# A change to a kernel

A Trainium2 kernel in raw Bass. Each change is traced through the code before it is run; then its result is given, and at the end why.

## The inputs

The reference program's inputs, by name, type and shape:

~~~text
L0_attn_x: float32 [16, 256, 128]
L0_attn_W_qkv: float32 [128, 384]
L0_attn_ln_gamma: float32 [8]
L0_attn_ln_beta: float32 [8]
L0_attn_W_proj: float32 [128, 128]
L0_attn_b_proj: float32 [128]
L0_ffn_Wqkv: float32 [6, 128, 3072]
L0_ffn_q_scale: float32 [6, 64]
L0_ffn_k_scale: float32 [6, 64]
L0_ffn_Wo: float32 [6, 1024, 128]
L0_ffn_ln_g: float32 [6, 128]
L0_ffn_ln_b: float32 [6, 128]
L0_ffn_W1: float32 [6, 128, 682]
L0_ffn_b1: float32 [6, 682]
L0_ffn_W2: float32 [6, 341, 128]
L0_ffn_b2: float32 [6, 128]
~~~

## The kernel

This version passes the check below. Parts that the changes do not touch are left out, as marked.

~~~python
import numpy as np
import concourse.bass as bass
from concourse import mybir
from contextlib import ExitStack
F32 = mybir.dt.float32
F32R = mybir.dt.float32r
I32 = mybir.dt.int32
ALU = mybir.AluOpType
ACT = mybir.ActivationFunctionType
AX = mybir.AxisListType
P = 128
SEQS, LEN, DM = 16, 256, 128
TOKENS = SEQS * LEN
BLOCKS = LEN // P
TILES = TOKENS // P
W1N, H1, DH1 = 64, 16, 8
DEPTH, HEADS, DH, WIN = 6, 16, 64, 32
INNER = HEADS * DH
PAIRS = HEADS // 2
OH = 4
OBATCHES = HEADS // OH
UNIT = 512
UH = UNIT // DH
NQK = 2 * INNER // UNIT
NV = INNER // UNIT
KEYS1 = P + WIN
SW = P + KEYS1
QK_SCALE = 8.0
LN_EPS = 1e-5
HID = int(DM * 4 * 2 / 3)
HTILE = [(0, 128), (128, 128), (256, HID - 256)]
GROUP = 2 * LEN
GROUPS = TOKENS // GROUP
NEG = 3.0e38
LN_IN_SCALE = 65536.0
HALF_LOG = 5.545177444479562
# ... lines 37 to 59 left out
def build(nc, x_in, w_first, wqkv, wo, qkscale, fw1, fw2, vectors, c_rot, c_small, out):
    ctx = ExitStack()
    with ctx:
        def sb(name, shape, dt=F32):
            return ctx.enter_context(nc.sbuf_tensor(name, shape, dt))
        def sem(name):
            return ctx.enter_context(nc.semaphore(name))
# ... lines 67 to 90 left out
        qk = sb("qk", [P, BLOCKS * NQK, UNIT])
# ... lines 92 to 97 left out
        V = sb("V", [P, 2, BLOCKS, INNER])
        NP_ = 4
        SM = sb("SM", [P, 2, SW])
# ... lines 101 to 103 left out
        ZP = P - WIN
        Pr = sb("Pr", [P, NP_, P + ZP + KEYS1])
        NT_ = 4
        PT = sb("PT", [P, NT_, SW])
# ... lines 108 to 110 left out
        banks = [ctx.enter_context(nc.psum_tensor(f"bank{i}", [P, 512], F32)) for i in range(8)]
        QB, TB, SB, PB, OB = banks[0:2], banks[2], banks[3:5], banks[5:7], banks[7]
        COUNTS = {
# ... lines 114 to 159 left out
        S = {n: sem(n) for n in (*COUNTS, "phase", "loaded", "attn_loaded", "ffn_loaded", "stored", "lane0", "lane1", "lane2", "lane3", "prep", "prep_ffn", "w1_ready", "o_copied", "o_t", "o_sum", "zeroed", "waited")}
        class Pass:
            def __init__(self, e, value, offset=0, known=None):
                self.e, self.value, self.offset = e, value, offset
                self.known = {} if known is None else known
            def __add__(self, n):
                return Pass(self.e, self.value, self.offset + n, self.known)
            def times(self, per):
                if per not in self.known:
                    self.known[per] = self.e.snap(self.value * per)
                return self.known[per]
        def wait(e, name, g, k):
            per, ahead = COUNTS[name]
            e.wait_ge(S[name], g.times(per) + (g.offset * per + ahead + k))
        def apart(e):
            e.sem_inc(S["waited"], 1)
        def give_ahead(e):
            for n, (_, ahead) in COUNTS.items():
                if ahead:
                    e.sem_inc(S[n], ahead)
            for n in ("lane0", "lane1", "lane2", "lane3", "o_t", "o_sum"):
                e.sem_inc(S[n], 1)
            e.sem_inc(S["phase"], PHASE_AHEAD)
        ENGINES = 4
        MEETINGS = 3
        PHASE_AHEAD = ENGINES + 1
        def meet(e, number):
            e.drain().then_inc(S["phase"], 1)
            e.wait_ge(S["phase"], number * ENGINES + PHASE_AHEAD)
            apart(e)
        block = ctx.enter_context(nc.Block())
        LANES = 4
# ... lines 192 to 195 left out
        WIDE = H1 * W1N
# ... lines 197 to 202 left out
        def bc(ap, n, inner):
            return ap.rearrange("p (n o) -> p n o", o=1).broadcast_to([P, n, inner])
        def rep(ap, n, inner):
            return ap.rearrange("p (o d) -> p o d", o=1).broadcast_to([P, n, inner])
        def h3(ap, d):
            return ap.rearrange("p (n d) -> p n d", d=d)
        V_ = nc.vector
        T_ = nc.tensor
        A_ = nc.scalar
        def mm(out, lhsT, rhs, start=True, stop=True, **k):
            return T_.matmul(out, lhsT, rhs, start=start, stop=stop, **k)
        def tr(out, in_, idn=None):
            return T_.transpose(out, in_, ident if idn is None else idn)
        stats_steps = []
        def lane_steps(lane):
# ... lines 218 to 220 left out
            A_KX = large[:, 0:2 * WIDE].rearrange("p (w k) -> p w k", w=2)
            A_S = large[:, 2 * WIDE:3 * WIDE]
            A_PT = A_S
            A_P = large[:, 3 * WIDE:4 * WIDE]
            A_xn, A_xnT = A_P[:, 0:P], A_P[:, P:2 * P]
            A_qk, A_qk2, A_sq = (A_P[:, 2 * P * k:2 * P * (k + 1)] for k in (1, 2, 3))
            A_V = small_[:, 0:2 * P]
# ... lines 228 to 232 left out
            rsum1, rden1 = st[:, 112:128], st[:, 128:144]
            def layernorm_steps(src, dst):
                two = (lambda i: V_.bn_stats(st6, src(i)), lambda i: V_.bn_aggr(mv, st6))
                stats_steps.extend(two)
# ... lines 237 to 243 left out
            def rsqrt_steps(v, tmp, y):
                return [
                    ("act", lambda i: nc.scalar.activation(tmp, v, ACT.Ln, scale=LN_IN_SCALE)),
                    ("act", lambda i: nc.scalar.activation(y, tmp, ACT.Exp, scale=-0.5, bias=vec_half[:, 0:1])),
                    ("dve", lambda i: nc.vector.scalar_tensor_tensor(tmp, v, -0.5, y, ALU.mult, ALU.mult)),
                    ("dve", lambda i: nc.vector.tensor_tensor(tmp, tmp, y, ALU.mult)),
                    ("dve", lambda i: nc.vector.scalar_tensor_tensor(y, tmp, 1.5, y, ALU.add, ALU.mult)),
                ]
            def project_qkv(i):
                mm(bank_a[:, 0:2 * P], A_xnT, A_w[:, 0:2 * P])
                for w in range(2):
                    last = mm(bank_b[:, w * P:(w + 1) * P], A_twice[:, w * P:(w + 1) * P], A_w[:, 2 * P:3 * P])
                return last
            def scores1(i):
                for w in range(2):
                    for half in range(2):
                        last = mm(pair[half][w * W1N:(w + 1) * W1N, :], A_qT[:, w * W1N:(w + 1) * W1N],
                                  A_KX[:, w, half * 512:(half + 1) * 512])
                return last
            def transpose_p(half):
                def f(i):
                    for t in range(4):
                        last = tr(pair[half][:, t * P:(t + 1) * P], A_P[:, (4 * half + t) * P:(4 * half + t + 1) * P])
                    return last
                return f
            def pv1(i):
                for t in range(8):
                    for w in range(2):
                        last = mm(bank_a[w * W1N:(w + 1) * W1N, t * 16:(t + 1) * 16],
                                  A_PT[:, t * P + w * W1N:t * P + (w + 1) * W1N],
                                  A_V[:, w * P + t * 16:w * P + (t + 1) * 16])
                return last
            n32 = 2 * H1
            s = []
            s += layernorm_steps(lambda i: X1[:, i, :], A_xn)
            s.append(("pe", lambda i: tr(bank_b[:, 0:P], A_xn)))
            s.append(("act", lambda i: A_.activation(A_xnT, bank_b[:, 0:P], ACT.Copy)))
            s.append(("act", lambda i: A_.activation(
                A_twice.rearrange("p (w r t) -> p w r t", w=2, r=2),
                bank_b[:, 0:P].rearrange("p (w o t) -> p w o t", w=2, o=1).broadcast_to([P, 2, 2, W1N]), ACT.Copy)))
            s.append(("pe", project_qkv))
            s.append(("dve", lambda i: V_.tensor_tensor(h3(A_V, P), h3(bank_b[:, 0:2 * P], P), rep(parity, 2, P), ALU.mult)))
            s.append(("dve", lambda i: V_.tensor_reduce(mean, h3(bank_a[:, 0:2 * P], DH1), axis=AX.X, op=ALU.add)))
            s.append(("dve", lambda i: V_.tensor_scalar(mean, mean, 1.0 / DH1, None, ALU.mult)))
            s.append(("dve", lambda i: V_.tensor_tensor(h3(A_qk, DH1), h3(bank_a[:, 0:2 * P], DH1), bc(mean, n32, DH1), ALU.subtract)))
            s.append(("dve", lambda i: V_.tensor_tensor(A_sq, A_qk, A_qk, ALU.mult)))
# ... lines 290 to 294 left out
            s.append(("dve", lambda i: V_.tensor_tensor(h3(A_qk2, DH1), h3(A_qk, DH1), rep(A_gb[:, DH1:2 * DH1], n32, DH1), ALU.add)))
            s.append(("pe", lambda i: (tr(bank_b[:, 0:P], A_qk2[:, 0:P]), tr(bank_a[:, 0:P], A_qk2[:, P:2 * P]))[1]))
            s.append(("act", lambda i: A_.activation(A_qT, bank_b[:, 0:P], ACT.Copy)))
            for w in range(2):
                s.append(("dve", lambda i, w=w: V_.tensor_tensor(
                    h3(A_KX[:, w, :], W1N), rep(bank_a[:, w * W1N:(w + 1) * W1N], H1, W1N), bc(head_mask, H1, W1N), ALU.mult)))
            s.append(("pe", scores1))
            for half in range(2):
                hh = slice(half * 8, half * 8 + 8)
                s.append(("dve", lambda i, half=half, hh=hh: V_.tensor_reduce(rsum1[:, hh], h3(pair[half][:, :], W1N), axis=AX.X, op=ALU.max)))
            for half in range(2):
                hh = slice(half * 8, half * 8 + 8)
                s.append(("dve", lambda i, half=half, hh=hh: V_.tensor_tensor(
                    h3(A_S[:, half * 512:(half + 1) * 512], W1N), h3(pair[half][:, :], W1N), bc(rsum1[:, hh], 8, W1N), ALU.subtract)))
            s.append(("act", lambda i: A_.activation(A_P, A_S, ACT.Exp)))
            s.append(("dve", lambda i: V_.tensor_reduce(rsum1, h3(A_P, W1N), axis=AX.X, op=ALU.add)))
            s.append(("dve", lambda i: V_.reciprocal(rden1, rsum1)))
            for half in range(2):
                s.append(("pe", transpose_p(half)))
                s.append(("act", lambda i, half=half: A_.activation(A_PT[:, half * 512:(half + 1) * 512], pair[half][:, :], ACT.Copy)))
            s.append(("pe", pv1))
            s.append(("dve", lambda i: V_.tensor_tensor(h3(A_o, DH1), h3(bank_a[:, 0:P], DH1), bc(rden1, H1, DH1), ALU.mult)))
            s.append(("pe", lambda i: tr(bank_b[:, 0:P], A_o)))
            s.append(("act", lambda i: A_.activation(A_oT, bank_b[:, 0:P], ACT.Copy)))
            s.append(("pe", lambda i: mm(bank_a[:, 0:P], A_oT, A_wp)))
            s.append(("dve", lambda i: V_.tensor_tensor(A_xn, X1[:, i, :], A_bp, ALU.add)))
            s.append(("dve", lambda i: V_.tensor_tensor(X1[:, i, :], bank_a[:, 0:P], A_xn, ALU.add)))
            s += layernorm_steps(lambda i: X1[:, i, :], A_z)
            s.append(("pe", lambda i: tr(bank_b[:, 0:P], A_z)))
            s.append(("act", lambda i: A_.activation(xT[:, bass.ds(i * P, P)], bank_b[:, 0:P], ACT.Copy)))
            return s
        def stage1(e, who):
            lanes = [lane_steps(lane) for lane in range(LANES)]
            n = len(lanes[0])
            with e.Fori(0, TILES // LANES) as i:
                tile = [e.snap(i * LANES + lane) for lane in range(LANES)]
                for k in range(n):
                    for lane, steps in enumerate(lanes):
                        engine, step = steps[k]
                        if engine == who:
                            e.wait_ge(S[f"lane{lane}"], i * n + (k + 1))
                            if step in stats_steps:
                                apart(e)
                            step(tile[lane]).then_inc(S[f"lane{lane}"], 1)
        QUNITS = [(b, u) for b in range(BLOCKS) for u in range(NQK)]
        VUNITS = [(b, v) for b in range(BLOCKS) for v in range(NV)]
        NQ = len(QUNITS)
        ORDER = {0: ("q", 0), 1: ("q", 1), 3: ("q", 2), 4: ("q", 3), 5: ("v", 0), 6: ("q", 4), 7: ("q", 5),
                 8: ("v", 1), 9: ("q", 6), 10: ("q", 7), 11: ("v", 2), 12: ("v", 3)}
        UNITS = list(ORDER.values())
        SEED_STEP = {5: 0, 11: 1}
        NEWTON_STEP = {6: 0, 12: 1}
        SCALE_STEP = {6: (0, 1), 7: (2, 3), 12: (4, 5), 13: (6, 7)}
        T_STEP = {9: (0,), 10: (1,), 11: (2,), 12: (3,), 13: (4,), 14: (5,), 15: (6, 7)}
        T_SIDE = (5, 7)
        SPLIT_STEP = 13
        STEPS = HEADS
        EXP_LAG, T_LAG, KEEP_LAG, PV_LAG = 1, 2, 3, 4
        busy = [n for n in ORDER if ORDER[n][0] == "q"]
        KEPT = {"act": [h for h in range(HEADS) if (h + KEEP_LAG) % STEPS in busy],
                "dve": [h for h in range(HEADS) if (h + KEEP_LAG) % STEPS not in busy]}
        def wait_kept(e, g, h):
            for who, heads in KEPT.items():
                if h % HEADS in heads:
                    wait(e, "pT_" + who, g, heads.index(h % HEADS) + 1 - (len(heads) if h < 0 else 0))
        def keep(e, n, g, who, copy):
            h = n - KEEP_LAG
            if 0 <= h < HEADS and h in KEPT[who]:
                wait(e, "pT_done", g, h + 1)
                wait(e, "pv_done", g, h + 1 - NT_)
                copy(PT[:, h % NT_, :], PB[h % 2][:, 0:SW]).then_inc(S["pT_" + who], 1)
        O_STEP = {OH * k + OH - 1 + PV_LAG + 1: k for k in range(OBATCHES)}
        OT_STEP = {n + 2: k for n, k in O_STEP.items()}
        Y_STEP = {STEPS + 7: (0, 1, 2, 3), STEPS + 8: (4, 5, 6, 7)}
        X_STEP = STEPS + 8
        O_IN_PASS = sum(n < STEPS for n in OT_STEP)
        TB_USES = []
        for n in range(STEPS):
            TB_USES += [("last o", OT_STEP[m]) for m in (n + STEPS,) if m in OT_STEP]
            TB_USES += [("y", 0) for m in (n + STEPS,) if m == min(Y_STEP)]
            TB_USES += [("qk", j) for j in T_STEP.get(n, ()) if j not in T_SIDE]
            TB_USES += [("o", OT_STEP[m]) for m in (n,) if m in OT_STEP]
        def tb_free(e, use, g, y, b, a):
            for kind, i in reversed(TB_USES[:TB_USES.index(use)]):
                if kind == "last o" and y:
                    return wait(e, "oT_kept", g + -1, i + 1)
                if kind == "y" and y:
                    return wait(e, "x_updated", g + -1, 1)
                if kind == "qk" and a:
                    return wait(e, "qkT_kept", g + 1, i + 1)
                if kind == "o" and b:
                    return wait(e, "oT_kept", g, i + 1)
            if b:
                wait(e, "qkT_kept", g, NQ)
            elif y:
                wait(e, "oT_kept", g + -1, O_IN_PASS)
        G_ = nc.gpsimd
        def t_bank(j):
            return QB[1] if j in T_SIDE else TB
        def a_pe(e, n, g, p, flags):
            if n == 0:
                wait(e, "xs_ready", g, 1)
            if n in ORDER:
                kind, i = ORDER[n]
                m = UNITS.index((kind, i))
                back = 0 if m >= 2 else 1
                bkind, bi = UNITS[m - 2]
                if bkind == "q":
                    wait(e, "rotated", g, bi + 1 - back * NQ)
                else:
                    wait(e, "v_kept", g, bi + 1 - back * len(VUNITS))
                if m == 1:
                    wait(e, "qkT_kept", g, 0)
                b, u = QUNITS[i] if kind == "q" else (VUNITS[i][0], NQK + VUNITS[i][1])
                high, low = (x[:, p, b * P:(b + 1) * P] for x in (xs_h, xs_l))
                cols = slice(u * UNIT, (u + 1) * UNIT)
                bank = QB[m % 2]
                mm(bank[:, :], high, wq_h[:, cols], True, False)
                mm(bank[:, :], low, wq_h[:, cols], False, False)
                mm(bank[:, :], high, wq_l[:, cols], False, True).then_inc(S["qkv_done"], 1)
            for j in T_STEP.get(n, ()):
                wait(e, "qk_scaled", g, j + 1)
                if j in T_SIDE:
                    wait(e, "v_kept", g, len(VUNITS))
                    wait(e, "qkT_kept", g, j - 1)
                else:
                    tb_free(e, ("qk", j), g + -1, *flags)
                for t in range(4):
                    last = tr(t_bank(j)[:, t * P:(t + 1) * P], qk[:, j, t * P:(t + 1) * P])
                last.then_inc(S["qkT_done"], 1)
        def a_act(e, n, g, p):
            if n in ORDER:
                kind, i = ORDER[n]
                m = UNITS.index((kind, i))
                wait(e, "qkv_done", g, m + 1)
                if kind == "q":
                    wait(e, "summed", g, i - 1)
                    A_.activation(sq[:, i % 2, :], QB[m % 2][:, :], ACT.Square).then_inc(S["squared"], 1)
                else:
                    b, v = VUNITS[i]
                    A_.activation(V[:, p, b, v * UNIT:(v + 1) * UNIT], QB[m % 2][:, :],
                                  ACT.Copy).then_inc(S["v_kept"], 1)
            if n in SEED_STEP:
                b = SEED_STEP[n]
                wait(e, "guarded", g, b + 1)
                wait(e, "normed", g, b)
                A_.activation(rnt[:, :], ss[:, b, :], ACT.Ln, scale=LN_IN_SCALE).then_inc(S["ln_done"], 1)
                wait(e, "ln_done", g, b + 1)
                A_.activation(rn0[:, :], rnt[:, :], ACT.Exp, scale=-0.5,
                              bias=vec_half[:, 0:1]).then_inc(S["seeded"], 1)
            for j in T_STEP.get(n, ()):
                b, u = QUNITS[j]
                wait(e, "qkT_done", g, j + 1)
                dst = (qT if u < NQK // 2 else kT)[:, p, (u % 2) * 4:(u % 2) * 4 + 4, b * P:(b + 1) * P]
                A_.activation(dst, t_bank(j)[:, :].rearrange("p (t c) -> p t c", t=4),
                              ACT.Copy).then_inc(S["qkT_kept"], 1)
        def a_dve(e, n, g, p):
            if n in ORDER and ORDER[n][0] == "q":
                i = ORDER[n][1]
                m = UNITS.index(ORDER[n])
                b, u = QUNITS[i]
                kind = 0 if u < NQK // 2 else 2
                bank = QB[m % 2]
                wait(e, "squared", g, i + 1)
                wait(e, "qk_added", g, i - 1)
                V_.tensor_tensor(h3(tc[:, i % 2, :], DH), h3(bank[:, :], DH), rep(tab[:, kind, b, :], UH, DH), ALU.mult)
                halves = dict(a=2, c=DH // 2)
                swapped = bank[:, :].rearrange("p (h a c) -> p h a c", **halves)[:, :, ::-1, :]
                sines = tab[:, kind + 1, b, :].rearrange("p (o a c) -> p o a c", o=1, a=2).broadcast_to([P, UH, 2, DH // 2])
                V_.tensor_tensor(ts[:, i % 2, :].rearrange("p (h a c) -> p h a c", **halves),
                                 swapped, sines, ALU.mult).then_inc(S["rotated"], 1)
                V_.tensor_reduce(ss[:, b, u * UH:(u + 1) * UH], h3(sq[:, i % 2, :], DH), axis=AX.X,
                                 op=ALU.add).then_inc(S["summed"], 1)
                if u == NQK - 1:
                    wait(e, "summed", g, i + 1)
                    V_.tensor_scalar(ss[:, b, :], ss[:, b, :], 1e-24, None, ALU.max).then_inc(S["guarded"], 1)
            if n in NEWTON_STEP:
                b = NEWTON_STEP[n]
                wait(e, "seeded", g, b + 1)
                V_.scalar_tensor_tensor(rnt[:, :], ss[:, b, :], -0.5, rn0[:, :], ALU.mult,
                                        ALU.mult).then_inc(S["newton"], 1)
                wait(e, "newton", g, 2 * b + 1)
                V_.tensor_tensor(rnt[:, :], rnt[:, :], rn0[:, :], ALU.mult).then_inc(S["newton"], 1)
                wait(e, "newton", g, 2 * b + 2)
                wait(e, "qk_scaled", g, 4 * b + 4 - NQ)
                V_.scalar_tensor_tensor(rn[:, b, :], rnt[:, :], 1.5, rn0[:, :], ALU.add,
                                        ALU.mult).then_inc(S["normed"], 1)
        def a_pool(e, n, g):
            if n in ORDER and ORDER[n][0] == "q":
                i = ORDER[n][1]
                wait(e, "rotated", g, i + 1)
                wait(e, "qkT_done", g, i + 1 - NQ)
                G_.tensor_tensor(qk[:, i, :], tc[:, i % 2, :], ts[:, i % 2, :], ALU.add).then_inc(S["qk_added"], 1)
            for j in SCALE_STEP.get(n, ()):
                b, u = QUNITS[j]
                wait(e, "normed", g, b + 1)
                wait(e, "qk_added", g, j + 1)
                G_.tensor_tensor(h3(qk[:, j, :], DH), h3(qk[:, j, :], DH),
                                 bc(rn[:, b, u * UH:(u + 1) * UH], UH, DH), ALU.mult).then_inc(S["qk_scaled"], 1)
        def b_pe(e, n, g, p):
            if n < HEADS:
                r = (n % 2) * DH
                if n == 0:
                    wait(e, "qkT_kept", g, NQ)
                    wait(e, "v_kept", g, len(VUNITS))
                wait(e, "masked", g, n - 1)
                q, k = qT[r:r + DH, p, n // 2, :], kT[r:r + DH, p, n // 2, :]
                mm(SB[n % 2][:, 0:P], q[:, 0:P], k[:, 0:P])
                mm(SB[n % 2][:, P:SW], q[:, P:LEN], k[:, P - WIN:LEN]).then_inc(S["s_done"], 1)
        def b_pe_late(e, n, g, p, flags):
            h = n - T_LAG
            if 0 <= h < HEADS:
                wait(e, "exp_done", g, h + 1)
                wait_kept(e, g, h - 2)
                pr, bank = Pr[:, h % NP_, :], PB[h % 2]
                tr(bank[:, 0:P], pr[:, 0:P])
                tr(bank[:, P:KEYS1], pr[0:WIN, P:2 * P], ident[0:WIN, 0:WIN])
                tr(bank[:, KEYS1:SW], pr[:, 2 * P:3 * P]).then_inc(S["pT_done"], 1)
            h = n - PV_LAG
            if 0 <= h < HEADS:
                wait_kept(e, g, h)
                if h % OH == 0:
                    wait(e, "o_read", g, h // OH)
                v = [V[:, p, b, h * DH:(h + 1) * DH] for b in range(BLOCKS)]
                pt = PT[:, h % NT_, :]
                out = [OB[:, (b * OH + h % OH) * DH:(b * OH + h % OH + 1) * DH] for b in range(BLOCKS)]
                mm(out[0], pt[:, 0:P], v[0])
                mm(out[1], pt[:, KEYS1:SW], v[1], True, False, skip_group_check=True)
                mm(out[1][0:WIN, :], pt[:, P:KEYS1], v[0], False, True,
                   skip_group_check=True).then_inc(S["pv_done"], 1)
            if n in OT_STEP:
                k = OT_STEP[n]
                wait(e, "o_divided", g, k + 1)
                if n < STEPS:
                    tb_free(e, ("o", k), g, *flags)
                else:
                    tb_free(e, ("last o", k), g + 1, *flags)
                for j in range(OH // 2):
                    for b in range(BLOCKS):
                        last = tr(TB[:, j * LEN + b * P:j * LEN + (b + 1) * P], osb[:, b, j * P:(j + 1) * P])
                last.then_inc(S["oT_done"], 1)
            for j in Y_STEP.get(n, ()):
                if j == 0:
                    wait(e, "oT_kept", g, OBATCHES)
                last = mm(TB[:, 0:LEN], wo_sb[:, j, :], oT[:, j, :], j == 0, j == PAIRS - 1, skip_group_check=True)
                if j == PAIRS - 1:
                    last.then_inc(S["y_done"], 1)
        def b_dve(e, n, g, at):
            if n < HEADS:
                wait(e, "s_done", g, n + 1)
                wait(e, "exp_done", g, n - 1)
                apart(e)
                for b, (lo, hi) in enumerate(((0, P), (P, SW))):
                    last = V_.tensor_tensor_reduce(
                        out=SM[:, n % 2, lo:hi], in0=SB[n % 2][:, lo:hi], in1=mask[:, lo:hi], scale=1.0,
                        scalar=NEG, op0=ALU.add, op1=ALU.min, accum_out=nmax[:, n, b:b + 1])
                last.then_inc(S["masked"], 1)
            keep(e, n, g, "dve", V_.tensor_copy)
            if n in O_STEP:
                k = O_STEP[n]
                heads = slice(k * OH, (k + 1) * OH)
                wait(e, "exp_done", g, (k + 1) * OH)
                wait(e, "o_divided", g, k - 3)
                V_.reciprocal(rden[:, :, heads], rsum[:, :, heads]).then_inc(S["recip_done"], 1)
            if n == X_STEP:
                wait(e, "y_done", g, 1)
                V_.tensor_tensor(xT[:, bass.ds(at, LEN)], TB[:, 0:LEN], xT[:, bass.ds(at, LEN)],
                                 ALU.add).then_inc(S["x_updated"], 1)
        def b_act(e, n, g):
            h = n - EXP_LAG
            if 0 <= h < HEADS:
                wait(e, "masked", g, h + 1)
                wait(e, "pT_done", g, h + 1 - NP_)
                pr = Pr[:, h % NP_, :]
                A_.activation(pr[:, 0:P], SM[:, h % 2, 0:P], ACT.Exp, scale=-1.0, bias=nmax[:, h, 0:1],
                              accum_out=rsum[:, 0, h:h + 1])
                A_.activation(pr[:, P + ZP:], SM[:, h % 2, P:SW], ACT.Exp, scale=-1.0, bias=nmax[:, h, 1:2],
                              accum_out=rsum[:, 1, h:h + 1]).then_inc(S["exp_done"], 1)
            keep(e, n, g, "act", lambda out, in_: A_.activation(out, in_, ACT.Copy))
        def b_act_late(e, n, g):
            if n in OT_STEP:
                k = OT_STEP[n]
                wait(e, "oT_done", g, k + 1)
                wait(e, "y_done", g, 0)
                A_.activation(oT[:, k * OH // 2:(k + 1) * OH // 2, :].rearrange("p j t -> p (j t)"), TB[:, :],
                              ACT.Copy).then_inc(S["oT_kept"], 1)
        def o_act(e, n, g):
            if n in O_STEP:
                k = O_STEP[n]
                wait(e, "pv_done", g, (k + 1) * OH)
                wait(e, "o_divided", g, k)
                A_.activation(oraw[:, :, :].rearrange("p b h -> p (b h)"), OB[:, :], ACT.Copy).then_inc(S["o_read"], 1)
        def o_pool(e, n, g):
            if n in O_STEP:
                k = O_STEP[n]
                heads = slice(k * OH, (k + 1) * OH)
                wait(e, "recip_done", g, k + 1)
                wait(e, "o_read", g, k + 1)
                wait(e, "oT_done", g, k)
                G_.tensor_tensor(osb[:, :, :].rearrange("p b (h d) -> p b h d", d=DH),
                                 oraw[:, :, :].rearrange("p b (h d) -> p b h d", d=DH),
                                 rden[:, :, heads].rearrange("p b (h o) -> p b h o", o=1)
                                 .broadcast_to([P, BLOCKS, OH, DH]), ALU.mult).then_inc(S["o_divided"], 1)
        def split_act(e, g, p, at):
            wait(e, "qkv_done", g, -12)
            A_.activation(xs_h[0:64, p, :], xT[0:64, bass.ds(at, LEN)], ACT.Copy).then_inc(S["xs_hi"], 1)
            A_.activation(xs_h[64:P, p, 1:LEN], xT[64:P, bass.ds(at, LEN - 1)], ACT.Copy).then_inc(S["xs_hi"], 1)
        def split_dve(e, g, p, at):
            wait(e, "xs_hi", g, 2)
            V_.tensor_tensor(xs_l[0:64, p, :], xT[0:64, bass.ds(at, LEN)],
                             xs_h[0:64, p, :].bitcast(F32), ALU.subtract)
            V_.tensor_tensor(xs_l[64:P, p, 1:LEN], xT[64:P, bass.ds(at, LEN - 1)],
                             xs_h[64:P, p, 1:LEN].bitcast(F32), ALU.subtract).then_inc(S["xs_ready"], 1)
        def pass_pe(e, g, p, at, y, b, a, x):
            flags = (y, b, a)
            for n in range(STEPS):
                if b:
                    b_pe(e, n, g, p)
                if y:
                    b_pe_late(e, n + STEPS, g + -1, 1 - p, flags)
                if a:
                    a_pe(e, n, g + 1, 1 - p, flags)
                if b:
                    b_pe_late(e, n, g, p, flags)
        def pass_act(e, g, p, at, y, b, a, x):
            for n in range(STEPS):
                if y:
                    b_act(e, n + STEPS, g + -1)
                    o_act(e, n + STEPS, g + -1)
                if b:
                    o_act(e, n, g)
                    b_act(e, n, g)
                if a:
                    a_act(e, n, g + 1, 1 - p)
                if x and n == SPLIT_STEP:
                    split_act(e, g + 2, p, at + 2 * LEN)
                if y:
                    b_act_late(e, n + STEPS, g + -1)
                if b:
                    b_act_late(e, n, g)
        def pass_dve(e, g, p, at, y, b, a, x):
            for n in range(STEPS):
                if y:
                    b_dve(e, n + STEPS, g + -1, at - LEN)
                if b:
                    b_dve(e, n, g, at)
                if a:
                    a_dve(e, n, g + 1, 1 - p)
                if x and n == SPLIT_STEP:
                    split_dve(e, g + 2, p, at + 2 * LEN)
        def pass_pool(e, g, p, at, y, b, a, x):
            for n in range(STEPS):
                if y:
                    o_pool(e, n + STEPS, g + -1)
                if b:
                    o_pool(e, n, g)
                if a:
                    a_pool(e, n, g + 1)
        def attention(e, layer, one_pass, split):
            first = Pass(e, e.snap(layer * SEQS))
            if split:
                split(e, first, 0, 0)
            one_pass(e, first + -1, 1, -LEN, False, False, True, True)
            one_pass(e, first, 0, 0, False, True, True, True)
            with e.Fori(0, SEQS // 2 - 2) as i:
                g = Pass(e, e.snap(layer * SEQS + i * 2))
                at = e.snap(i * (2 * LEN))
                one_pass(e, g + 1, 1, at + LEN, True, True, True, True)
                one_pass(e, g + 2, 0, at + 2 * LEN, True, True, True, True)
            for n in range(SEQS - 3, SEQS + 1):
                one_pass(e, first + n, n % 2, n * LEN, True, n < SEQS, n < SEQS - 1, n < SEQS - 2)
        FT1, FT2, FY, FW = banks[0:2], banks[0], banks[1], banks[2:8]
        NT = GROUP // P
        xf = qk[:, 0:2, :]
        tok = flat(V[:, :, :, :])
        xn = oT[:, 0:4, :].rearrange("p (s j) t -> p s (j t)", s=2)
        xnf = qk[:, 2:4, :]
        f_h, f_l = (x[:, 0:2 * GROUP].rearrange("p (s t) -> p s t", s=2) for x in (wq_h, wq_l))
        gate = qk[:, 4:7, :]
        hid = [[sq[:, 0, :], sq[:, 1, :], tc[:, 0, :]], [tc[:, 1, :], ts[:, 1, :], qk[:, 7, :]]]
        f_st = ts[:, 0, 0:6 * TILES]
        f_mv = ts[:, 0, 192:192 + 2 * TILES].rearrange("p (t c) -> p t c", c=2)
        f_v, f_y, f_t, f_i = (ts[:, 0, 256 + TILES * k:256 + TILES * (k + 1)] for k in range(4))
        F_ORDER = [(j, k) for j in range(3) for k in (1, 0)]
        def f_shift_dve(e, g, i, p):
            at = i * GROUP
            wait(e, "f_t1", g, -1)
            two = dict(a=2, c=LEN)
            V_.tensor_copy(xf[0:64, p, :], xT[0:64, at:at + GROUP])
            V_.tensor_copy(xf[64:P, p, :].rearrange("p (a c) -> p a c", **two)[:, :, 1:],
                           xT[64:P, at:at + GROUP].rearrange("p (a c) -> p a c", **two)[:, :, 0:LEN - 1]
                           ).then_inc(S["f_shifted"], 1)
        def f_rows_pe(e, g, i, p):
            wait(e, "f_shifted", g, 1)
            wait(e, "f_tok", g, -1)
            for t in range(NT):
                last = tr(FT1[p][:, t * P:(t + 1) * P], xf[:, p, t * P:(t + 1) * P])
            last.then_inc(S["f_t1"], 1)
        def f_rows_act(e, g, i, p):
            wait(e, "f_t1", g, 1)
            A_.activation(tok[:, i * GROUP:(i + 1) * GROUP], FT1[p][:, :], ACT.Copy).then_inc(S["f_tok"], 1)
        def f_rows_dve(e, g, i, p):
            if i == 0:
# ... lines 698 to 705 left out
        def f_deviation_dve(e, layer):
# ... lines 707 to 712 left out
            def chain(ins):
                nonlocal n
                n += 1
                ins.then_inc(S["f_chain"], 1)
                wait(e, "f_chain", g, n)
            chain(last)
            chain(V_.tensor_scalar(f_v, f_mv[:, :, 1], LN_EPS, None, ALU.add))
            chain(V_.tensor_scalar(f_i.bitcast(I32), f_v.bitcast(I32), 1, None, ALU.logical_shift_right))
            chain(V_.tensor_scalar(f_y.bitcast(I32), f_i.bitcast(I32), -1.0, 1597463007.0, ALU.mult, ALU.add))
            for _ in range(3):
# ... lines 723 to 726 left out
        def f_norm_dve(e, g, i, p):
            wait(e, "f_t2", g, -1)
            for t in range(NT):
                row = i * NT + t
                at = tok[:, (i * NT + t) * P:(i * NT + t + 1) * P]
                last = V_.tensor_scalar(xn[:, p, t * P:(t + 1) * P], at, f_mv[:, row, 0:1], f_y[:, row:row + 1],
                                        ALU.subtract, ALU.mult)
            last.then_inc(S["f_normed"], 1)
        def f_t2_pe(e, g, i, p):
            wait(e, "f_normed", g, 1)
            wait(e, "f_xn", g, 0)
            for t in range(NT):
                last = tr(FT2[:, t * P:(t + 1) * P], xn[:, p, t * P:(t + 1) * P])
            last.then_inc(S["f_t2"], 1)
        def f_scale_act(e, g, i, p):
            wait(e, "f_t2", g, 1)
            wait(e, "f_split", g, -1)
            A_.activation(xnf[:, p, :], FT2[:, :], ACT.Identity, scale=vec[:, 0:1],
                          bias=vec[:, 1:2]).then_inc(S["f_xn"], 1)
            wait(e, "f_xn", g, 1)
            wait(e, "f_w1", g, -6)
            A_.activation(f_h[:, p, :], xnf[:, p, :], ACT.Copy).then_inc(S["f_hi"], 1)
        def f_split_pool(e, g, i, p):
            wait(e, "f_hi", g, 1)
            G_.tensor_tensor(f_l[:, p, :], xnf[:, p, :], f_h[:, p, :].bitcast(F32),
                             ALU.subtract).then_inc(S["f_split"], 1)
        def f_w1_pe(e, g, i, p):
            h, l = f_h[:, p, :], f_l[:, p, :]
            wait(e, "f_split", g, 1)
            for m, (j, k) in enumerate(F_ORDER):
                lo, size = HTILE[j]
                wait(e, "f_gelu" if k else "f_gated", g, j - 2)
                c = slice(k * HID + lo, k * HID + lo + size)
                mm(FW[m][0:size, :], w1_h[:, c], h, True, False)
                mm(FW[m][0:size, :], w1_l[:, c], h, False, False)
                mm(FW[m][0:size, :], w1_h[:, c], l, False, True).then_inc(S["f_w1"], 1)
        def f_gelu_act(e, g, i, p):
            for j, (lo, size) in enumerate(HTILE):
                wait(e, "f_w1", g, 2 * j + 1)
                wait(e, "f_gated", g, j - 2)
                A_.activation(gate[0:size, j, :], FW[2 * j][0:size, :], ACT.Gelu,
                              bias=vec[0:size, 5 + j:6 + j]).then_inc(S["f_gelu"], 1)
        def f_gate_dve(e, g, i, p):
            for j, (lo, size) in enumerate(HTILE):
                wait(e, "f_w1", g, 2 * j + 2)
                wait(e, "f_gelu", g, j + 1)
                if j == 0:
                    wait(e, "f_w2", g, -1)
                V_.scalar_tensor_tensor(hid[p][j][0:size, :], FW[2 * j + 1][0:size, :], vec[0:size, 2 + j:3 + j],
                                        gate[0:size, j, :], ALU.add, ALU.mult).then_inc(S["f_gated"], 1)
        def f_w2_pe(e, g, i, p):
            wait(e, "f_x", g, 0)
            for j, (lo, size) in enumerate(HTILE):
                wait(e, "f_gated", g, j + 1)
                last = mm(FY[:, :], w2_sb[0:size, j, :], hid[p][j][0:size, :], j == 0, j == 2)
            last.then_inc(S["f_w2"], 1)
        def f_x_dve(e, g, i, p):
            at = i * GROUP
            wait(e, "f_w2", g, 1)
            V_.scalar_tensor_tensor(xT[:, at:at + GROUP], FY[:, :], vec[:, 8:9], xT[:, at:at + GROUP],
                                    ALU.add, ALU.add).then_inc(S["f_x"], 1)
        F_PASS = {"pe": ((f_t2_pe, 1), (f_w1_pe, 0), (f_w2_pe, -1)),
                  "act": ((f_scale_act, 1), (f_gelu_act, 0)),
                  "dve": ((f_norm_dve, 2), (f_gate_dve, 0), (f_x_dve, -1)),
                  "pool": ((f_split_pool, 1),)}
        def feed_forward(e, layer, who):
            rows = {"pe": f_rows_pe, "act": f_rows_act, "dve": f_rows_dve}.get(who)
            first = Pass(e, e.snap(layer * GROUPS))
            if who == "act":
                prepare_ffn_act(e, layer)
            if who == "dve":
                for p in range(2):
                    V_.memset(xf[64:P, p, :].rearrange("p (a c) -> p a c", a=2)[:, :, 0:1], 0.0)
            if rows:
                for i in range(GROUPS):
                    rows(e, first + i, i, i % 2)
            if who == "dve":
                f_deviation_dve(e, layer)
            if who == "pool":
                prepare_ffn_pool(e, layer)
            if who == "pe":
                e.wait_ge(S["w1_ready"], layer + 1)
            for n in range(-2, GROUPS + 1):
                for stage, ahead in F_PASS[who]:
                    i = n + ahead
                    if 0 <= i < GROUPS:
                        stage(e, first + i, i, i % 2)
        C3 = 3 * INNER
        CA = C3 // 2
        def prepare_act(e, layer):
            A_.preload_act_table_set("natural_log_exp_and_others")
            e.wait_ge(S["attn_loaded"], layer * 48 + 48)
            A_.activation(wq_h[:, 0:CA], wq_raw[:, 0:CA], ACT.Copy).then_inc(S["prep"], 1)
            A_.activation(wq_h[:, CA:], wq_raw[:, CA:], ACT.Copy).then_inc(S["prep"], 1)
        def prepare_dve(e, layer):
            for x in (xs_h, xs_l):
                V_.memset(x[64:P, :, 0:1].bitcast(F32), 0.0)
# ... lines 824 to 831 left out
            V_.tensor_tensor(wq_l[:, 0:CA], wq_raw[:, 0:CA], wq_h[:, 0:CA].bitcast(F32), ALU.subtract)
        def prepare_pool(e, layer):
            e.wait_ge(S["prep"], layer * 2 + 2)
            G_.tensor_tensor(wq_l[:, CA:], wq_raw[:, CA:], wq_h[:, CA:].bitcast(F32), ALU.subtract)
        def prepare_ffn_act(e, layer):
            e.wait_ge(S["ffn_loaded"], layer * 48 + 48)
            A_.activation(w1_h[:, :], w1_raw[:, :], ACT.Copy).then_inc(S["prep_ffn"], 1)
        def prepare_ffn_pool(e, layer):
            e.wait_ge(S["prep_ffn"], layer + 1)
            G_.tensor_tensor(w1_l[:, :], w1_raw[:, :], w1_h[:, :].bitcast(F32), ALU.subtract).then_inc(S["w1_ready"], 1)
        o_in = qk[:, 0, :]
        o_out = qk[:, 1:3, :]
        def finish(e, who):
            with e.Fori(0, GROUPS) as i:
                if who == "act":
                    e.wait_ge(S["o_t"], i + 1)
                    A_.activation(o_in, xT[:, bass.ds(i * GROUP, GROUP)], ACT.Copy).then_inc(S["o_copied"], 1)
                if who == "pe":
                    e.wait_ge(S["o_copied"], i + 1)
                    e.wait_ge(S["o_sum"], i + 1)
                    for t in range(NT):
                        last = tr(FT1[0][:, t * P:(t + 1) * P], o_in[:, t * P:(t + 1) * P])
                    last.then_inc(S["o_t"], 1)
                if who == "dve":
                    e.wait_ge(S["o_t"], i + 2)
                    V_.tensor_tensor(X1[:, bass.ds(i * NT, NT), :], X1[:, bass.ds(i * NT, NT), :],
                                     h3(FT1[0][:, :], P), ALU.add).then_inc(S["o_sum"], 1)
        def program(e, who, one_pass, split, prepare):
            stage1(e, who)
            meet(e, 1)
            with e.Fori(0, DEPTH) as layer:
                if prepare:
                    prepare(e, layer)
                meet(e, layer * MEETINGS + 2)
                attention(e, layer, one_pass, split)
                meet(e, layer * MEETINGS + 3)
                feed_forward(e, layer, who)
                meet(e, layer * MEETINGS + 4)
            finish(e, who)
        @block.sync
        def _(sp):
            for dst, src in ((X1[:, :, :], x_in.rearrange("(t p) d -> p t d", p=P)), (small[:, :], c_small),
                             (w1_raw[:, 0:w_first.shape[1]], w_first),
                             (rot[:, :, :, :].rearrange("p a b c -> p (a b c)"), c_rot)):
                sp.dma_start(dst, src).then_inc(S["loaded"], 16)
            with sp.Fori(0, DEPTH) as layer:
                sp.wait_ge(S["phase"], layer * (MEETINGS * ENGINES) + (3 - MEETINGS) * ENGINES + PHASE_AHEAD)
                sp.dma_start(wq_raw[:, :], wqkv[layer, :, :]).then_inc(S["attn_loaded"], 16)
                sp.dma_start(wo_sb[:, :, :].rearrange("p a b -> p (a b)"), wo[layer, :, :]).then_inc(S["attn_loaded"], 16)
                sp.dma_start(qks[:, :, :].rearrange("p a b -> p (a b)"), qkscale[layer, :, :]).then_inc(S["attn_loaded"], 16)
                sp.wait_ge(S["phase"], layer * (MEETINGS * ENGINES) + ENGINES + PHASE_AHEAD)
                sp.dma_start(w1_raw[:, :], fw1[layer, :, :]).then_inc(S["ffn_loaded"], 16)
                sp.dma_start(w2_sb[:, :, :].rearrange("p a b -> p (a b)"), fw2[layer, :, :]).then_inc(S["ffn_loaded"], 16)
                sp.dma_start(vec[:, :], vectors[layer, :, :]).then_inc(S["ffn_loaded"], 16)
            o = out.rearrange("(t p) d -> p t d", p=P)
            for i in range(GROUPS):
                sp.wait_ge(S["o_sum"], i + 2)
                sp.dma_start(o[:, i * NT:(i + 1) * NT, :], X1[:, i * NT:(i + 1) * NT, :]).then_inc(S["stored"], 16)
            sp.wait_ge(S["stored"], 16 * GROUPS)
        @block.gpsimd
        def _(pool):
            give_ahead(pool)
            G_.memset(Pr[:, :, :], 0.0).then_inc(S["zeroed"], 1)
            G_.memset(vec_half[:, :], HALF_LOG).then_inc(S["zeroed"], 1)
            program(pool, "pool", pass_pool, None, prepare_pool)
        @block.scalar
        def _(act):
            act.wait_ge(S["loaded"], 64)
            act.wait_ge(S["zeroed"], 2)
            A_.preload_act_table_set("natural_log_exp_and_others")
            program(act, "act", pass_act, split_act, prepare_act)
        @block.vector
        def _(dve):
            dve.wait_ge(S["loaded"], 64)
            program(dve, "dve", pass_dve, split_dve, prepare_dve)
        @block.tensor
        def _(pe):
            pe.wait_ge(S["loaded"], 64)
            program(pe, "pe", pass_pe, None, None)
def kernel(L0_attn_x, L0_attn_W_qkv, L0_attn_ln_gamma, L0_attn_ln_beta, L0_attn_W_proj, L0_attn_b_proj, L0_ffn_Wqkv,
           L0_ffn_q_scale, L0_ffn_k_scale, L0_ffn_Wo, L0_ffn_ln_g, L0_ffn_ln_b, L0_ffn_W1, L0_ffn_b1, L0_ffn_W2,
           L0_ffn_b2):
    import concourse.bacc as bacc
    from concourse.bass_utils import run_bass_kernel_spmd
    a = lambda x: np.ascontiguousarray(x)
    wide = lambda x: np.broadcast_to(a(x)[None, :], (P, x.shape[0]))
    first = np.concatenate([a(L0_attn_W_qkv), a(L0_attn_W_proj), wide(L0_attn_b_proj), wide(L0_attn_ln_gamma),
                            wide(L0_attn_ln_beta)], 1)
    scales = np.stack([a(L0_ffn_q_scale), a(L0_ffn_k_scale)], 1).reshape(DEPTH, 1, 2 * DH)
    w2 = np.zeros((DEPTH, 3 * P, DM), np.float32)
    w2[:, :HID] = a(L0_ffn_W2)
    vectors = np.zeros((DEPTH, P, 9), np.float32)
    vectors[:, :, 0], vectors[:, :, 1], vectors[:, :, 8] = a(L0_ffn_ln_g), a(L0_ffn_ln_b), a(L0_ffn_b2)
    for k in range(2):
        for j, (lo, size) in enumerate(HTILE):
            vectors[:, :size, 2 + 3 * k + j] = a(L0_ffn_b1)[:, k * HID + lo:k * HID + lo + size]
    c_rot, c_small = consts()
    arrays = {
        "x_in": a(L0_attn_x).reshape(TOKENS, DM),
        "w_first": first,
        "wqkv": a(L0_ffn_Wqkv),
        "wo": a(L0_ffn_Wo).reshape(DEPTH, PAIRS, P, DM).transpose(0, 2, 1, 3).reshape(DEPTH, P, PAIRS * DM),
        "qkscale": np.broadcast_to(scales, (DEPTH, P, 2 * DH)),
        "fw1": a(L0_ffn_W1),
        "fw2": w2.reshape(DEPTH, 3, P, DM).transpose(0, 2, 1, 3).reshape(DEPTH, P, 3 * DM),
        "vectors": vectors,
        "c_rot": c_rot,
        "c_small": c_small,
    }
    arrays = {k: np.ascontiguousarray(v) for k, v in arrays.items()}
    nc = bacc.Bacc("TRN2", target_bir_lowering=False, num_devices=1)
    args = [nc.dram_tensor(k, v.shape, mybir.dt.from_np(v.dtype), kind="ExternalInput").ap() for k, v in arrays.items()]
    out = nc.dram_tensor("out", (TOKENS, DM), F32, kind="ExternalOutput").ap()
    build(nc, *args, out)
    r = run_bass_kernel_spmd(nc, [arrays], core_ids=[0])
    return r.results[0]["out"].reshape(SEQS, LEN, DM)
~~~

## The check

Each version is built for the chip and then run in the instruction-level simulator with its race detector on. The run must end, and the outputs must be finite and agree with the reference within bounds. A version can fail by a data race, a semaphore race, a deadlock, NaN or inf, wrong values, a read of memory that it has not written, or a refusal by the build. The simulator fills memory that was never written with NaN and refuses most reads of bytes that still belong to an earlier tile.

## Change 1, to the kernel above

~~~diff
--- before.py
+++ after.py
@@ -339,18 +339,18 @@
         QUNITS = [(b, u) for b in range(BLOCKS) for u in range(NQK)]
         VUNITS = [(b, v) for b in range(BLOCKS) for v in range(NV)]
         NQ = len(QUNITS)
-        ORDER = {0: ("q", 0), 1: ("q", 1), 3: ("q", 2), 4: ("q", 3), 5: ("v", 0), 6: ("q", 4), 7: ("q", 5),
-                 8: ("v", 1), 9: ("q", 6), 10: ("q", 7), 11: ("v", 2), 12: ("v", 3)}
+        LEAD = 4
+        ORDER = {0: ("q", 0), 2: ("q", 1), 4: ("q", 2), 6: ("q", 3), 8: ("q", 4), 9: ("v", 0), 10: ("q", 5),
+                 11: ("v", 1), 12: ("q", 6), 13: ("v", 2), 14: ("q", 7), 15: ("v", 3)}
         UNITS = list(ORDER.values())
-        SEED_STEP = {5: 0, 11: 1}
-        NEWTON_STEP = {6: 0, 12: 1}
-        SCALE_STEP = {6: (0, 1), 7: (2, 3), 12: (4, 5), 13: (6, 7)}
-        T_STEP = {9: (0,), 10: (1,), 11: (2,), 12: (3,), 13: (4,), 14: (5,), 15: (6, 7)}
-        T_SIDE = (5, 7)
-        SPLIT_STEP = 13
+        SEED_STEP = {7: 0, 15: 1}
+        NEWTON_STEP = {8: 0, 16: 1}
+        SCALE_STEP = {8: (0,), 9: (1,), 10: (2,), 11: (3,), 16: (4, 5), 17: (6, 7)}
+        T_STEP = {9: (0,), 10: (1,), 13: (2,), 14: (3,), 17: (4,), 18: (5,), 19: (6, 7)}
+        SPLIT_STEP = 8
         STEPS = HEADS
         EXP_LAG, T_LAG, KEEP_LAG, PV_LAG = 1, 2, 3, 4
-        busy = [n for n in ORDER if ORDER[n][0] == "q"]
+        busy = [(n - LEAD) % STEPS for n in ORDER if ORDER[n][0] == "q"]
         KEPT = {"act": [h for h in range(HEADS) if (h + KEEP_LAG) % STEPS in busy],
                 "dve": [h for h in range(HEADS) if (h + KEEP_LAG) % STEPS not in busy]}
         def wait_kept(e, g, h):
@@ -372,7 +372,7 @@
         for n in range(STEPS):
             TB_USES += [("last o", OT_STEP[m]) for m in (n + STEPS,) if m in OT_STEP]
             TB_USES += [("y", 0) for m in (n + STEPS,) if m == min(Y_STEP)]
-            TB_USES += [("qk", j) for j in T_STEP.get(n, ()) if j not in T_SIDE]
+            TB_USES += [("qk", j) for j in T_STEP.get(n + LEAD, ())]
             TB_USES += [("o", OT_STEP[m]) for m in (n,) if m in OT_STEP]
         def tb_free(e, use, g, y, b, a):
             for kind, i in reversed(TB_USES[:TB_USES.index(use)]):
@@ -389,8 +389,6 @@
             elif y:
                 wait(e, "oT_kept", g + -1, O_IN_PASS)
         G_ = nc.gpsimd
-        def t_bank(j):
-            return QB[1] if j in T_SIDE else TB
         def a_pe(e, n, g, p, flags):
             if n == 0:
                 wait(e, "xs_ready", g, 1)
@@ -403,8 +401,6 @@
                     wait(e, "rotated", g, bi + 1 - back * NQ)
                 else:
                     wait(e, "v_kept", g, bi + 1 - back * len(VUNITS))
-                if m == 1:
-                    wait(e, "qkT_kept", g, 0)
                 b, u = QUNITS[i] if kind == "q" else (VUNITS[i][0], NQK + VUNITS[i][1])
                 high, low = (x[:, p, b * P:(b + 1) * P] for x in (xs_h, xs_l))
                 cols = slice(u * UNIT, (u + 1) * UNIT)
@@ -414,13 +410,9 @@
                 mm(bank[:, :], high, wq_l[:, cols], False, True).then_inc(S["qkv_done"], 1)
             for j in T_STEP.get(n, ()):
                 wait(e, "qk_scaled", g, j + 1)
-                if j in T_SIDE:
-                    wait(e, "v_kept", g, len(VUNITS))
-                    wait(e, "qkT_kept", g, j - 1)
-                else:
-                    tb_free(e, ("qk", j), g + -1, *flags)
+                tb_free(e, ("qk", j), g + -1, *flags)
                 for t in range(4):
-                    last = tr(t_bank(j)[:, t * P:(t + 1) * P], qk[:, j, t * P:(t + 1) * P])
+                    last = tr(TB[:, t * P:(t + 1) * P], qk[:, j, t * P:(t + 1) * P])
                 last.then_inc(S["qkT_done"], 1)
         def a_act(e, n, g, p):
             if n in ORDER:
@@ -446,7 +438,7 @@
                 b, u = QUNITS[j]
                 wait(e, "qkT_done", g, j + 1)
                 dst = (qT if u < NQK // 2 else kT)[:, p, (u % 2) * 4:(u % 2) * 4 + 4, b * P:(b + 1) * P]
-                A_.activation(dst, t_bank(j)[:, :].rearrange("p (t c) -> p t c", t=4),
+                A_.activation(dst, TB[:, :].rearrange("p (t c) -> p t c", t=4),
                               ACT.Copy).then_inc(S["qkT_kept"], 1)
         def a_dve(e, n, g, p):
             if n in ORDER and ORDER[n][0] == "q":
@@ -536,6 +528,7 @@
             for j in Y_STEP.get(n, ()):
                 if j == 0:
                     wait(e, "oT_kept", g, OBATCHES)
+                    tb_free(e, ("y", 0), g + 1, *flags)
                 last = mm(TB[:, 0:LEN], wo_sb[:, j, :], oT[:, j, :], j == 0, j == PAIRS - 1, skip_group_check=True)
                 if j == PAIRS - 1:
                     last.then_inc(S["y_done"], 1)
@@ -613,7 +606,9 @@
                 if y:
                     b_pe_late(e, n + STEPS, g + -1, 1 - p, flags)
                 if a:
-                    a_pe(e, n, g + 1, 1 - p, flags)
+                    a_pe(e, n + LEAD, g + 1, 1 - p, flags)
+                if x and n >= STEPS - LEAD:
+                    a_pe(e, n - (STEPS - LEAD), g + 2, p, flags)
                 if b:
                     b_pe_late(e, n, g, p, flags)
         def pass_act(e, g, p, at, y, b, a, x):
@@ -624,12 +619,14 @@
                 if b:
                     o_act(e, n, g)
                     b_act(e, n, g)
+                if y:
+                    b_act_late(e, n + STEPS, g + -1)
                 if a:
-                    a_act(e, n, g + 1, 1 - p)
+                    a_act(e, n + LEAD, g + 1, 1 - p)
+                if x and n >= STEPS - LEAD:
+                    a_act(e, n - (STEPS - LEAD), g + 2, p)
                 if x and n == SPLIT_STEP:
                     split_act(e, g + 2, p, at + 2 * LEN)
-                if y:
-                    b_act_late(e, n + STEPS, g + -1)
                 if b:
                     b_act_late(e, n, g)
         def pass_dve(e, g, p, at, y, b, a, x):
@@ -639,7 +636,9 @@
                 if b:
                     b_dve(e, n, g, at)
                 if a:
-                    a_dve(e, n, g + 1, 1 - p)
+                    a_dve(e, n + LEAD, g + 1, 1 - p)
+                if x and n >= STEPS - LEAD:
+                    a_dve(e, n - (STEPS - LEAD), g + 2, p)
                 if x and n == SPLIT_STEP:
                     split_dve(e, g + 2, p, at + 2 * LEN)
         def pass_pool(e, g, p, at, y, b, a, x):
@@ -649,11 +648,15 @@
                 if b:
                     o_pool(e, n, g)
                 if a:
-                    a_pool(e, n, g + 1)
-        def attention(e, layer, one_pass, split):
+                    a_pool(e, n + LEAD, g + 1)
+                if x and n >= STEPS - LEAD:
+                    a_pool(e, n - (STEPS - LEAD), g + 2)
+        def attention(e, layer, one_pass, lead, split):
             first = Pass(e, e.snap(layer * SEQS))
             if split:
                 split(e, first, 0, 0)
+            for n in range(LEAD):
+                lead(e, n, first)
             one_pass(e, first + -1, 1, -LEN, False, False, True, True)
             one_pass(e, first, 0, 0, False, True, True, True)
             with e.Fori(0, SEQS // 2 - 2) as i:
@@ -856,14 +859,14 @@
                     e.wait_ge(S["o_t"], i + 2)
                     V_.tensor_tensor(X1[:, bass.ds(i * NT, NT), :], X1[:, bass.ds(i * NT, NT), :],
                                      h3(FT1[0][:, :], P), ALU.add).then_inc(S["o_sum"], 1)
-        def program(e, who, one_pass, split, prepare):
+        def program(e, who, one_pass, lead, split, prepare):
             stage1(e, who)
             meet(e, 1)
             with e.Fori(0, DEPTH) as layer:
                 if prepare:
                     prepare(e, layer)
                 meet(e, layer * MEETINGS + 2)
-                attention(e, layer, one_pass, split)
+                attention(e, layer, one_pass, lead, split)
                 meet(e, layer * MEETINGS + 3)
                 feed_forward(e, layer, who)
                 meet(e, layer * MEETINGS + 4)
@@ -893,21 +896,21 @@
             give_ahead(pool)
             G_.memset(Pr[:, :, :], 0.0).then_inc(S["zeroed"], 1)
             G_.memset(vec_half[:, :], HALF_LOG).then_inc(S["zeroed"], 1)
-            program(pool, "pool", pass_pool, None, prepare_pool)
+            program(pool, "pool", pass_pool, a_pool, None, prepare_pool)
         @block.scalar
         def _(act):
             act.wait_ge(S["loaded"], 64)
             act.wait_ge(S["zeroed"], 2)
             A_.preload_act_table_set("natural_log_exp_and_others")
-            program(act, "act", pass_act, split_act, prepare_act)
+            program(act, "act", pass_act, lambda e, n, g: a_act(e, n, g, 0), split_act, prepare_act)
         @block.vector
         def _(dve):
             dve.wait_ge(S["loaded"], 64)
-            program(dve, "dve", pass_dve, split_dve, prepare_dve)
+            program(dve, "dve", pass_dve, lambda e, n, g: a_dve(e, n, g, 0), split_dve, prepare_dve)
         @block.tensor
         def _(pe):
             pe.wait_ge(S["loaded"], 64)
-            program(pe, "pe", pass_pe, None, None)
+            program(pe, "pe", pass_pe, lambda e, n, g: a_pe(e, n, g, 0, None), None, None)
 def kernel(L0_attn_x, L0_attn_W_qkv, L0_attn_ln_gamma, L0_attn_ln_beta, L0_attn_W_proj, L0_attn_b_proj, L0_ffn_Wqkv,
            L0_ffn_q_scale, L0_ffn_k_scale, L0_ffn_Wo, L0_ffn_ln_g, L0_ffn_ln_b, L0_ffn_W1, L0_ffn_b1, L0_ffn_W2,
            L0_ffn_b2):
~~~

### Trace

1. The diff, hunk by hunk.
   - `LEAD = 4`, with new `ORDER`, `SEED_STEP`, `NEWTON_STEP`, `SCALE_STEP`, `T_STEP`, `SPLIT_STEP` and `busy`; `T_SIDE` goes. Touches QB, TB, ss, rnt, rn0, rn, qk, xs_h/xs_l, and the ACT/DVE share of PT copies.
   - `TB_USES`: qk entries indexed by `n + LEAD`.
   - `t_bank` goes; all qk transposes use TB. The `m == 1` wait on qkT_kept and the T_SIDE waits go.
   - `b_pe_late`: `tb_free(e, ("y", 0), g + 1, *flags)` added.
   - `pass_*`: group g+1 runs steps 4..19; group g+2 runs steps 0..3 at n = 12..15 when `x`. In `pass_act`, the y-side `b_act_late` moves ahead of `a_act`.
   - `attention` and `program` gain `lead`; the four engines pass one.

2. Which units does each pass run? In pass -1, the a-steps are group 0, 4..19, after `for n in range(LEAD): lead(e, n, first)` ran 0..3. At n = 12..15, `x` is true and group 1 gets 0..3. The last pass with `x` is 13 (`n < SEQS - 2`), which leads group 15; pass 14 gives 15 its steps 4..19. Each group gets every step once. In `lead`, PE flags are `None`, but `T_STEP` has no key below 9, so `*flags` is never reached.

3. The QB ring. UNITS is q0 q1 q2 q3 q4 v0 q5 v1 q6 v2 q7 v3. Even m (QB[0]): q0 q2 q4 q5 q6 q7. Odd m (QB[1]): q1 q3 v0 v1 v2 v3. For m = 0, `bkind` is q7 and the wait is rotated at g, 8 - 8 = 0: every rotation of the previous group. For m = 1 it is v3, with v_kept 4 - 4 = 0. For m = 2, rotated 1. DVE rotates only after `squared`, so ACT's read is covered too. Was the removed `wait(e, "qkT_kept", g, 0)` needed? It guarded transposes 5 and 7 in QB[1]; none goes there now. Closed.

4. xs buffers. At n = 8 of pass g, `split_act` writes xs[p] for g+2 and waits on qkv_done at 12(g+2) - 12, which is group g's twelfth unit; g is the previous user of slot p. The lead at n = 12 waits on xs_ready of g+2, incremented by DVE at its n = 8. The DVE x update at n = 8 writes columns at-LEN..at while the split reads from at+2·LEN: disjoint.

5. The norm chain of one group. q3 rotates at step 6, sets `guarded` to 1; ACT seeds at 7; DVE Newton at 8; pool scales at 8..11; PE transposes 0 at 9. For the second block: q7 at 14, ACT seed at 15, Newton at 16, scales at 16 and 17, transposes at 17..19. At n = 12 the code runs step 16 of g+1 before step 0 of g+2 on DVE and pool. Does q0 of g+2 overwrite ss[:, 0] early? Its reader Ln finished before `seeded` 1, awaited by DVE at step 8 of g+1. ss[:, 1] is next written at step 8, after its Newton. rnt and rn0 are held by `wait(e, "normed", g, b)`. Closed.

6. qk slots. The pool add of q0 for g+2 at n = 12 waits on qkT_done at 1 - 8, thus transpose 0 of g+1, done at n = 5. q1 at n = 14 needs transpose 1 from n = 6. q2 at n = 0 of the next pass needs transpose 2 from n = 9. q4 at step 8, n = 4, needs transpose 4 from n = 13. All lie earlier in PE order.

7. TB. OT_STEP is {10:0, 14:1, 18:2, 22:3}. TB_USES by n: 2 last o 2; 5 qk0; 6 last o 3, qk1; 7 y; 9 qk2; 10 qk3, o0; 13 qk4; 14 qk5, o1; 15 qk6, qk7. PE issues y-side late, then `a_pe`, then `b_pe_late` for g, the same order.
   - Does y overwrite qk1 before ACT reads it? The added `tb_free` yields qkT_kept of g+1 at 2.
   - The open y group covers n = 7 and 8; T_STEP has no key 11 or 12, so nothing enters TB between.
   - qk2 waits on x_updated, so DVE's read is over.
   - last o 2 waits on qkT_kept g, 8, from the previous pass.
   - Ends: in pass -1, qk0 finds no earlier use, and the `meet` orders it. In pass 15 (a false), last o 3 falls back to last o 2, and o0 to y. In pass 16, last o 2 takes `oT_kept` at O_IN_PASS = 2, which is o1 of group 15.

8. Could the TB waits form a cycle? At n = 6, PE's last o 3 waits for qk0's copy, in ACT's n = 5. Then qk1 waits for oT_kept 4. ACT at n = 6 runs `b_act_late` for the y side first, then `a_act`: with the old order it would have waited on transpose 1 first. The move removes that cycle. At n = 10, PE does qk3 then o0; ACT does `a_act(14)` then `b_act_late(10)`. At n = 14 PE does qk5, q1, o1; ACT does qk5 copy, q1 square, o1 copy. At n = 15, qk7 waits for qk6's copy, whose own wait is for qk6, and ACT's waits ahead of it are for work of earlier steps. No cycle.

9. V, qT and kT. V[1-p] is first written at step 9, n = 5, while group g-1's last PV is issued at n = 3. ACT's `o_act` at n = 4 (O_STEP 20) waits on pv_done 16. Since the lead holds only q units, no V write comes before n = 5. qT/kT slot 1-p is first written at n = 5; ACT waited on masked 16 of g-1 at n = 0, after all its score matmuls. PE then needs qkT_kept 8 and v_kept 4 before group g+1's scores.

10. KEPT. busy becomes 12, 14, 0, 2, 4, 6, 8, 10. So ACT keeps odd heads and DVE even heads, eight each. COUNTS is left out, but the old sets were eight and eight as well, so the per-group counts stay equal. PT writes still wait on pv_done and PB reuse on `wait_kept`. For h = -2, head 14 is DVE's index 7: 8 - 8 = 0, the previous group's last copy.

11. Pool and DVE waiting on each other: DVE's q_i needs qk_added i-1, the add of q_(i-2), earlier in pool's list. Pool's scale at 16 needs DVE's Newton at 16, which needs ACT at n = 11, which needs DVE at n = 10. Every dependency points to an earlier or the same step and in list order.

12. Operands and space: no allocation is added; transposes into TB stay 512 fp32, one 2 KiB bank, which the Trainium skill's PSUM page gives as the limit of one output. GpSimd still touches only SBUF.

13. Weighing: no fault was found. The riskiest new access is y's start in TB while qk1 may still be read there; `tb_free(e, ("y", 0), g + 1, *flags)` closes it, and the moved `b_act_late` closes the matching deadlock. The unseen COUNTS keep their per-group sizes, since unit, head and block numbers are unchanged. The forecast is a pass.

Verdict before the run: it passes the check (chance of passing: 90 in 100).

### Result

The version passed the check.

## Why change 1 passed

A near version failed with a data race:

~~~text
PsumBankConflict: PSUM bank conflict (core 0): Activation READ(bank2) and the earlier PE WRITE(bank2) both use PSUM bank 2, partitions 0-31, and nothing orders them: the earlier instruction is PE instruction #1536 and engine Activation is only synchronized with PE instructions through #1525.
Prior Instruction I-6556 :  PE Matmult out=[dt.float32@bank2_set:[[512, 128], [1, 256]]] in=[dt.float32@oT_set+512:[[2048, 128], [1, 256]], dt.float32@wo_sb_set+256:[[1024, 128], [1, 128]]] start_tensor_calc=False stop_tensor_calc=False tile_size=(128, 128) tile_position=(0, 0) 
[cut]
~~~

From that version to this one:

~~~diff
--- before.py
+++ after.py
@@ -529,4 +529,5 @@
                 if j == 0:
                     wait(e, "oT_kept", g, OBATCHES)
+                    tb_free(e, ("y", 0), g + 1, *flags)
                 last = mm(TB[:, 0:LEN], wo_sb[:, j, :], oT[:, j, :], j == 0, j == PAIRS - 1, skip_group_check=True)
                 if j == PAIRS - 1:
~~~

TB (`banks[2]`) is shared by the qk transposes, the o transposes and the y product. The place that could most easily break is n = 7, where y starts there. `T_STEP` indexed by `n + LEAD` now puts qk1's transposes at n = 6, after the last o transpose. `wait(e, "oT_kept", g, OBATCHES)` covers that o copy, but not ACT's later copy of qk1. The added `tb_free(e, ("y", 0), g + 1, *flags)` finds qk1 as the last use before y and waits for `qkT_kept` at 2 of the next group.

Without that line, the near run reported Activation READ(bank2) against PE WRITE(bank2), with ACT synchronized only through PE #1525. The write, #1536, has oT offset 512 and wo_sb offset 256, so it is y's j = 2. Counting the matmuls and transposes back (three y, two scores, six for PT and PV) makes #1525 qk1's last transpose. The reader is therefore likely qk1's copy, since the message does not print the read's operands.

In the kernel before the change, T_STEP began at 9, after y, so the `oT_kept` wait was enough. The rule, that two engines need an order on one bank and quadrant, is in the message and the Trainium skill's PSUM page.

On a chip. No chip run of this version is shown, and a pass in the simulator leaves that open.

The trace in hindsight. The forecast was right. Step 7 decided it: it placed qk1 just before y and asked whether y overwrites it before ACT reads; the near run confirms that this danger was real. The result agrees with the TB and ring arithmetic of steps 3 to 9 under the simulator. Steps 4 and 10 rested on COUNTS, which is left out: the twelve per group for `qkv_done` and the eight each for the PT copies were inferred from unit and head numbers. The deadlock in step 8 under the old ACT order follows from the code and is not run.

To carry over. When a software-pipelined schedule moves uses of a shared PSUM bank, list the bank's uses in the new order and check that each new writer waits for the copy of the use now directly before it, not the one that used to be there.
